# A change to a kernel

A Trainium2 kernel in raw Bass. Each change is traced through the code before it is run; then its result is given, and at the end why.

## The inputs

From the reference program:

~~~python
kernel_name = 'mk_vit_tower_postln_d1_tok_img768_r4_eac02f'
~~~

The reference program's inputs, by name, type and shape:

~~~text
x: float32 [16, 96, 96, 3]
L0_tok_W: float32 [768, 192]
L0_tok_b: float32 [192]
L0_attn_w_qkv: float32 [2304, 192]
L0_attn_w_out: float32 [192, 768]
L0_attn_b_out: float32 [192]
L0_attn_scale: float32 [12]
L0_ffn_Wr: float32 [192, 8]
L0_ffn_br: float32 [8]
L0_ffn_Wgu: float32 [8, 192, 384]
L0_ffn_bgu: float32 [8, 384]
L0_ffn_Wd: float32 [8, 192, 192]
L0_ffn_bd: float32 [8, 192]
~~~

## The kernel

This version passes the check below. Parts that the changes do not touch are left out, as marked.

~~~python
import math
import concourse.bass as bass
from concourse import mybir
from contextlib import ExitStack
D = 192
DA, DB = 128, 64
PD, NC = 768, 6
B, SEQ = 16, 36
T = B * SEQ
TH = T // 2
H, DH = 12, 64
NP = H // 2
# ... lines 13 to 15 left out
IMG = 3
GRP = IMG * SEQ
SIZES = [GRP] * (B // IMG) + [SEQ * (B % IMG)] * (B % IMG > 0)
# ... lines 19 to 24 stand in the diff
ALPHA, LIMIT = 1.702, 7.0
GLU_LIMIT = LIMIT / (1.0 + math.exp(-ALPHA * LIMIT))
MASKED = -2.0 ** 126
C_TOKB, C_BOUT, C_SCALE, C_BR, C_BGU, C_IOTA, C_WR, C_BD = 0, 2, 4, 10, 18, 42, 50, 66
C_SMALL = C_BD + D
TD = 96
# ... lines 31 to 35 left out
def vit_layer(nc, xw_in, w_qkv_a, w_qkv_b, w_out, w_gu_a, w_gu_b, w_down, small, out):
# ... lines 37 to 41 left out
    with ctx:
        def sb(name, shape, dt=f32):
            return ctx.enter_context(nc.sbuf_tensor(name, shape, dt))
# ... lines 45 to 59 left out
        V = reg_x[:, 0:NG * PD].rearrange("p (g n) -> p g n", g=NG)
        reg_q = sb("reg_q", [128, 2 * NP * T])
        qk = reg_q[:, :].rearrange("p (m n) -> p m n", m=2 * NP)
# ... lines 63 to 71 left out
        Pr = reg_p[:, 0:12 * GRP].rearrange("p (k n) -> p k n", k=2)
        PT = reg_p[:, 12 * GRP:24 * GRP].rearrange("p (k n) -> p k n", k=2)
        Pr2 = sb("Pr2", [128, 6 * GRP])
        wout = sb("wout", [128, NP, D])
        sm = sb("sm", [128, C_SMALL])
        hT = sb("hT", [128, 3, T], f32r)
        hb = sb("hb", [128, 2, T])
        rnorm = sb("rnorm", [128, 2, T])
        oT = sb("oT", [128, 2, NP, GRP])
# ... lines 81 to 87 stand in the diff
        zvar = sb("zvar", [128, 2, 3])
        zrstd = sb("zrstd", [128, 2, 3])
        znb = sb("znb", [128, 3])
        ident = sb("ident", [128, 128])
        fold = sb("fold", [128, 128])
        minus_r = sb("minus_r", [128, 128], f32r)
        ident_r = sb("ident_r", [128, 128], f32r)
        onehot = sb("onehot", [128, E * 128], f32r)
# ... lines 96 to 102 stand in the diff
        bup1 = sb("bup1", [128, NT])
        tbo = sb("tbo", [128, 2])
        small_eps = sb("small_eps", [128, 1])
        warm = sb("warm", [128, 1])
        half = sb("half", [128, 1])
        euler = sb("euler", [128, 1])
# ... lines 109 to 115 left out
        lg = sb("lg", [128, 8])
        top = sb("top", [128, 8])
        top_i = sb("top_i", [128, 8], u32)
# ... lines 119 to 125 stand in the diff
        def two(ap):
# ... lines 127 to 132 stand in the diff
        (s_filler, s_fill, s_sel, s_const, s_smprep, s_smhi, s_xhi, s_xlo, s_whi, s_wlod, s_wlop, s_tok, s_hthi, s_htlo, s_hb,
         s_qk, s_sq, s_raw, s_ssq, s_ssk, s_fold, s_root, s_eps0, s_rec0, s_r0, s_nln, s_r, s_v, s_vev, s_qn, s_kn0, s_kn,
         s_s, s_mx, s_sub, s_e, s_sum, s_rinv, s_p, s_pt, s_ptev, s_pv, s_oev, s_op,
         s_st, s_mv, s_ve, s_rstd, s_h1, s_ht, s_h1hi, s_h1lo, s_lgm, s_lg, s_top, s_gap, s_ti, s_idx, s_egap,
         s_rs, s_p1, s_far, s_p2, s_w2, s_wt, s_w2hi, s_w2lo,
         s_gm, s_um, s_bm, s_glu, s_u, s_b, s_act, s_ahi, s_alo, s_alod, s_dn, s_z, s_zd, s_zt, s_zs,
         s_zst, s_zmv, s_zve, s_zrstd, s_znb, s_res) = [
            sem(n) for n in (
                "s_filler s_fill s_sel s_const s_smprep s_smhi s_xhi s_xlo s_whi s_wlod s_wlop s_tok s_hthi s_htlo s_hb "
                "s_qk s_sq s_raw s_ssq s_ssk s_fold s_root s_eps0 s_rec0 s_r0 s_nln s_r s_v s_vev s_qn s_kn0 s_kn "
                "s_s s_mx s_sub s_e s_sum s_rinv s_p s_pt s_ptev s_pv s_oev s_op "
                "s_st s_mv s_ve s_rstd s_h1 s_ht s_h1hi s_h1lo s_lgm s_lg s_top s_gap s_ti s_idx s_egap "
                "s_rs s_p1 s_far s_p2 s_w2 s_wt s_w2hi s_w2lo "
# ... lines 146 to 173 left out
        uses = [("qk", m) for m in range(10)] + [("sum", 0), ("qk", 10), ("qk", 11), ("v", 0), ("v", 1), ("sum", 1)]
        uses += [("v", g) for g in range(2, NG)]
        slot = {use: 2 * (n % 4) for n, use in enumerate(uses)}
        def slot_read(use):
# ... lines 178 to 180 left out
            kind, j = uses[n - 4]
# ... lines 182 to 195 stand in the diff
        def e_bank(n):
# ... lines 197 to 201 left out
        def _(sp):
            for c in range(NC):
                sp.dma_start(xs[:, c], xw_in[c]).then_inc(s_x[c], 16)
                if c == 0:
                    sp.dma_start(sm[:, :], small).then_inc(s_small, 16)
            for k in range(len(pieces)):
# ... lines 208 to 211 left out
                if k == 5:
                    sp.dma_start(wout[:, :, :], w_out).then_inc(s_wo, 16)
            for j in range(6):
                sp.wait_ge(s_res, j + 1)
                sp.dma_start(out[TD * j:TD * j + TD, :], res[0:TD, j, :]).then_inc(s_out, 16)
# ... lines 217 to 225 stand in the diff
                pool.wait_ge(s_sel, n)
                nc.gpsimd.affine_select(out=ap, in_=ap, compare_op=ALU.not_equal, fill=value, base=base,
                                        pattern=pattern, channel_multiplier=1).then_inc(s_sel, 1)
            nc.gpsimd.affine_select(out=ident[:, :], in_=ident[:, :], compare_op=ALU.not_equal, fill=1.0, base=0,
# ... lines 230 to 233 left out
            for i in range(2):
                fill(mask_lf.rearrange("p (a n) -> p a n", a=IMG), -64 * i, [[-1, IMG], [0, SEQ]], 1.0, 3 + 2 * i)
                fill(mask_rf.rearrange("p (h a n) -> p h a n", h=HB, a=IMG), -64 * i, [[0, HB], [-1, IMG], [0, SEQ]],
# ... lines 237 to 240 left out
            def w_lo(k):
# ... lines 242 to 244 left out
                if k in P_WD:
# ... lines 246 to 249 left out
                    nc.gpsimd.tensor_tensor(wd[:, c:c + 4, 192:256], raw[:, :, DA:D], f(wd[:, c:c + 4, 128:192]),
                                            ALU.subtract).then_inc(s_wlop, 1)
                else:
                    dst = piece_dst(k)
                    if k >= 8:
                        pool.wait_ge(s_v, NG)
# ... lines 256 to 265 left out
            def k_norm(g):
                n, o = SIZES[g], OFFS[g]
                kk = qk[:, NP:2 * NP, o:o + n]
# ... lines 269 to 271 left out
                nc.gpsimd.tensor_tensor(kk, kk, rnorm[:, 1:2, o:o + n].to_broadcast([128, NP, n]),
                                        ALU.mult).then_inc(s_kn, 1)
            def probs(u):
                n = SIZES[u // 2]
# ... lines 276 to 279 left out
            def root(g, n, ve, done):
# ... lines 281 to 287 stand in the diff
                pool.wait_ge(s_zve, a + 1)
                nc.gpsimd.tensor_tensor(zrstd[0:TD, a, :], zvar[0:TD, a, :], half[0:TD, :].to_broadcast([TD, 3]),
                                        ALU.pow).then_inc(s_zrstd, 1)
            def act_lo(n):
                pool.wait_ge(s_ahi, n + 1)
                nc.gpsimd.tensor_tensor(acts[:, n % NACT, 1], act_f[:, n % 4], f(acts[:, n % NACT, 0]),
                                        ALU.subtract).then_inc(s_alo, 1)
            pool.wait_ge(s_qn, 1)
            w_lo(6)
            pool.wait_ge(s_kn0, 1)
# ... lines 298 to 326 stand in the diff
                    z_root(0)
            z_root(1)
        @block.scalar
        def _(act):
            def x_hi(c):
                act.wait_ge(s_x[c], 16)
                nc.scalar.activation(xw[:, c, 0, :], xs[:, c, :], ACT.Copy).then_inc(s_xhi, 1)
            def w_hi(k):
                act.wait_ge(*arrival(k))
                raw = raw_piece(k)
                if k in P_WD:
                    c = 4 * P_WD.index(k)
                    dst = wd[:, c:c + 4, 0:D]
                    raw = raw.rearrange("p (c n) -> p c n", c=4)
                else:
                    dst = piece_dst(k)[:, 0, :]
                    if k >= 8:
                        act.wait_ge(s_v, NG)
                nc.scalar.activation(dst, raw, ACT.Copy).then_inc(s_whi, 1)
            act.wait_ge(s_small, 16)
            nc.scalar.activation(small_hi[:, :], sm[:, C_WR:C_SMALL], ACT.Copy).then_inc(s_smhi, 1)
# ... lines 348 to 351 left out
            for t in range(2):
                act.wait_ge(s_tok, t + 1)
                nc.scalar.activation(two(hT[:, t]), halves(4 + 2 * t), ACT.Identity,
                                     bias=sm[:, C_TOKB + t:C_TOKB + t + 1]).then_inc(s_hthi, 1)
# ... lines 356 to 362 left out
            def square(m):
                act.wait_ge(s_qk, m + 1)
                if 4 <= m % NP:
                    act.wait_ge(s_ssk if m >= NP else s_ssq, m % NP - 3)
# ... lines 367 to 369 left out
                nc.scalar.activation(two(dst), halves(slot["qk", m]), ACT.Square).then_inc(s_sq, 1)
            def root(t):
                act.wait_ge(s_fold, t + 1)
                nc.scalar.activation(two(rnorm[:, t]), halves(slot["sum", t]), ACT.Sqrt).then_inc(s_root, 1)
            def first_root(t):
                act.wait_ge(s_rec0, t + 1)
                nc.scalar.activation(rnorm[:, t, 0:GRP], rnorm[:, t, 0:GRP], ACT.Sqrt).then_inc(s_r0, 1)
# ... lines 377 to 380 left out
            def norm_exp(t):
                act.wait_ge(s_nln, t + 1)
                nc.scalar.activation(rnorm[:, t, GRP:T], rnorm[:, t, GRP:T], ACT.Exp, scale=-0.5).then_inc(s_r, 1)
            def v_evac(g):
# ... lines 385 to 388 left out
                nc.scalar.activation(V[0:n, g].rearrange("p (a n) -> p a n", a=2),
                                     ps[0:n, slot["v", g]:slot["v", g] + 2, 0:PD // 2], ACT.Copy).then_inc(s_vev, 1)
# ... lines 391 to 395 left out
            nc.scalar.activation(warm[:, :], sm[:, C_SCALE:C_SCALE + 1], ACT.Sqrt)
            act.wait_ge(s_const, 1)
            root(0)
# ... lines 399 to 403 left out
            root(1)
# ... lines 405 to 410 left out
            def exps(u):
                n = SIZES[u // 2]
# ... lines 413 to 416 left out
                nc.scalar.activation(probabilities(u)[0:n, 0:6 * n].rearrange("p (b n) -> p b n", b=2),
                                     ps[0:n, b:b + 2, 0:HB * n], ACT.Exp).then_inc(s_e, 1)
            def pt_evac(u):
                n = SIZES[u // 2]
                act.wait_ge(s_pt, u + 1)
                if u >= 2:
                    act.wait_ge(s_pv, u - 1)
                nc.scalar.activation(PT[0:n, u % 2, 0:6 * n].rearrange("p (b n) -> p b n", b=2),
                                     ps[0:n, 4:6, 0:HB * n], ACT.Copy).then_inc(s_ptev, 1)
            def o_evac(u):
# ... lines 427 to 445 stand in the diff
                    act.wait_ge(s_w2, 2 * g)
                nc.scalar.activation(rt[0:n, 0:2], top_i[0:n, 0:2], ACT.Copy).then_inc(s_idx, 1)
                act.wait_ge(s_idx, g + 1)
                for j in range(2):
                    nc.scalar.activation(far[0:n, j, :], iota, ACT.Abs, bias=rt[0:n, j:j + 1], scale=-1.0)\
                        .then_inc(s_far, 1)
                act.wait_ge(s_p1, g + 1)
# ... lines 453 to 468 stand in the diff
                act.wait_ge(s_gm, n + 1)
                if n >= 4:
                    act.wait_ge(s_act, n - 3)
                nc.scalar.activation(glu[:, n % 4], ps[:, e_bank(n), 0:TH], ACT.Gelu_apprx_sigmoid,
                                     bias=sm[:, cg:cg + 1]).then_inc(s_glu, 1)
            def act_hi(n):
                act.wait_ge(s_act, n + 1)
                if n >= NACT:
                    act.wait_ge(s_dn, n - NACT + 1)
                nc.scalar.activation(acts[:, n % NACT, 0], act_f[:, n % 4], ACT.Copy).then_inc(s_ahi, 1)
# ... lines 479 to 483 left out
            def z_copy(a):
# ... lines 485 to 487 left out
                nc.scalar.activation(zT[:, 0], ps[:, ACC, 0:TH], ACT.Copy).then_inc(s_z, 1)
            def z_evac():
                act.wait_ge(s_zt, 1)
                nc.scalar.activation(zs[0:TD, 0:2, :], ps[0:TD, z_bank(0), 0:2 * D].rearrange("p (i n) -> p i n", i=2),
                                     ACT.Copy).then_inc(s_zs, 1)
# ... lines 493 to 507 stand in the diff
                if k >= 6:
# ... lines 509 to 551 stand in the diff
                    z_evac()
# ... lines 553 to 557 left out
        def _(dve):
# ... lines 559 to 569 left out
            nc.vector.reciprocal(inv_scale[:, :], sm[:, C_SCALE:C_SCALE + NP]).then_inc(s_smprep, 1)
            nc.vector.tensor_scalar_add(bup1[:, :], sm[:, C_BGU:C_BGU + 2 * NT].rearrange(
                "p (s u k) -> p s u k", s=NPAIR, u=2)[:, :, 1], 1.0).then_inc(s_smprep, 1)
            nc.vector.tensor_tensor(tbo[:, :], sm[:, C_TOKB:C_TOKB + 2], sm[:, C_BOUT:C_BOUT + 2],
                                    ALU.add).then_inc(s_smprep, 1)
            dve.wait_ge(s_smhi, 1)
            nc.vector.tensor_tensor(small_lo[:, :], sm[:, C_WR:C_SMALL], f(small_hi[:, :]),
# ... lines 577 to 583 left out
            nc.vector.scalar_tensor_tensor(out=two(hT[:, 2]), in0=halves(4), scalar=sm[:, C_TOKB:C_TOKB + 1],
                                           in1=two(f(hT[:, 0])), op0=ALU.add, op1=ALU.subtract).then_inc(s_htlo, 1)
            dve.wait_ge(s_hthi, 2)
            nc.vector.scalar_tensor_tensor(out=two(hT[up, 1]), in0=ps[up, 6:8, 0:TH],
                                           scalar=sm[up, C_TOKB + 1:C_TOKB + 2], in1=two(f(hT[up, 1])),
# ... lines 589 to 594 left out
            nc.vector.tensor_copy(mask_r[:, :], mask_rf).then_inc(s_const, 1)
            def raw(m):
                dve.wait_ge(s_sq, m + 1)
                if m < NP:
                    nc.vector.tensor_scalar(two(qk[:, m]), halves(slot["qk", m]), inv_scale[:, m:m + 1], None,
                                            ALU.mult).then_inc(s_raw, 1)
                else:
                    nc.vector.tensor_copy(two(qk[:, m]), halves(slot["qk", m])).then_inc(s_raw, 1)
# ... lines 603 to 609 left out
            def first_norm(t):
                dve.wait_ge(s_root, t + 1)
                nc.vector.tensor_scalar_add(rnorm[:, t, 0:GRP], rnorm[:, t, 0:GRP], NORM_EPS).then_inc(s_eps0, 1)
                dve.wait_ge(s_eps0, t + 1)
                nc.vector.reciprocal(rnorm[:, t, 0:GRP], rnorm[:, t, 0:GRP]).then_inc(s_rec0, 1)
            def q_norm(g):
                n, o = SIZES[g], OFFS[g]
                qq = qk[:, 0:NP, o:o + n]
                if g == 0:
                    dve.wait_ge(s_r0, 1)
                    dve.wait_ge(s_raw, NP)
# ... lines 621 to 638 left out
            for m in range(1, 12):
                raw(m)
                if m < NP:
# ... lines 642 to 650 left out
            def row_max(u):
                n = SIZES[u // 2]
# ... lines 653 to 656 left out
                nc.vector.reduce_max(mx_r[0:n, u % 2, :].rearrange("p (b h) -> p b h", b=2),
                                     ps[0:n, b:b + 2, 0:HB * n].rearrange("p b (h j) -> p b h j", h=HB),
                                     X).then_inc(s_mx, 1)
            def sum_recip(u):
                n = SIZES[u // 2]
# ... lines 662 to 669 left out
            def statistics(g, src, st_done, mv_done, ve_done):
# ... lines 671 to 673 left out
                nc.vector.bn_aggr(mv[0:n, :], stats[0:n, :]).then_inc(mv_done, 1)
# ... lines 675 to 687 stand in the diff
                nc.vector.tensor_scalar(h1[0:n, g % 2, 0:D], ps[0:n, L_BANK, 0:D], mv[0:n, 0:1], rstd[0:n, 0:1],
                                        ALU.subtract, ALU.mult).then_inc(s_h1, 1)
# ... lines 690 to 708 stand in the diff
                if g >= 1:
                    dve.wait_ge(s_w2, 2 * g)
                nc.vector.tensor_scalar(rt[0:n, 2:3], top[0:n, 1:2], top[0:n, 0:1], None, ALU.subtract)\
# ... lines 712 to 727 stand in the diff
                dve.wait_ge(s_um, n + 1)
                if n >= 4:
                    dve.wait_ge(s_act, n - 3)
                nc.vector.tensor_scalar(upw[:, n % 4], ps[:, e_bank(n) + 1, 0:TH], bup1[:, c:c + 1], LIMIT + 1,
                                        ALU.add, ALU.min).then_inc(s_u, 1)
# ... lines 733 to 737 left out
            def expert_in(n):
                up_in(n)
# ... lines 740 to 748 left out
            def act_lo(n):
                dve.wait_ge(s_ahi, n + 1)
                nc.vector.tensor_tensor(acts[:, n % NACT, 1], act_f[:, n % 4], f(acts[:, n % NACT, 0]),
                                        ALU.subtract).then_inc(s_alod, 1)
# ... lines 753 to 757 left out
            def z_tile(a, i):
                if a == 0:
                    return zs[0:TD, i, :]
                return ps[0:TD, z_bank(1) + i // 2, D * (i % 2):D * (i % 2) + D]
# ... lines 762 to 778 left out
            row_max(0)
# ... lines 780 to 850 stand in the diff
                    expert_act(n - 1)
                if n < NT + 4:
                    up_in(n)
                    weigh(n - 1)
# ... lines 855 to 862 stand in the diff
                    ln2_stats(0, n - NT - 6)
# ... lines 864 to 869 left out
            act_lo(2 * NT - 2)
            act_lo(2 * NT - 1)
# ... lines 872 to 877 left out
        def _(pe):
# ... lines 879 to 885 stand in the diff
            for t in range(2):
# ... lines 887 to 889 left out
            for c in range(1, NC):
                hi, lo = xw[:, c, 0], xw[:, c, 1]
                pe.wait_ge(s_xhi, c)
                for t in range(2):
                    for wx, px in ((hi, hi), (hi, lo), (lo, hi)):
                        if t == 0 and wx is hi and px is lo:
                            pe.wait_ge(s_xlo, c)
                        for a in range(2):
                            last = mm(ps[:, 4 + 2 * t + a, 0:TH], wx[:, T + 128 * t:T + 128 * t + 128],
                                      px[:, TH * a:TH * a + TH], start=False,
                                      stop=(c == NC - 1 and wx is lo))
                    if c == NC - 1:
                        last.then_inc(s_tok, 1)
            def wide(bank, w_a, w_b, x, a):
                cols = slice(TH * a, TH * a + TH)
                out_ap = ps[:, bank, 0:TH]
                mm(out_ap, w_a(0), x[:, 0, cols], start=True, stop=False)
                mm(out_ap, w_a(1), x[:, 0, cols], start=False, stop=False)
                mm(out_ap, w_a(0), x[:, 2, cols], start=False, stop=False)
                mm(out_ap, w_b(0), x[:, 1, cols], start=False, stop=False)
                return mm(out_ap, w_b(1), x[:, 1, cols], start=False, stop=True)
            def first_qk():
# ... lines 912 to 924 left out
                for k in range(2):
                    for a in range(2):
                        last = mm(ps[:, a, 0:TH], wb[:, k, 0:128], hT[:, 1, TH * a:TH * a + TH], start=False,
                                  stop=(k == 1))
                last.then_inc(s_qk, 1)
            def qk_unit(m):
# ... lines 931 to 936 left out
                if slot_read(("qk", m)):
                    pe.wait_ge(*slot_read(("qk", m)))
                for a in range(2):
                    last = wide(slot["qk", m] + a, lambda k: wqkv[:, s, 0, k, cols],
                                lambda k: wqkv[:, s, 1, k, cols], hT, a)
                last.then_inc(s_qk, 1)
            def norm_sum(t):
# ... lines 944 to 946 left out
                for a in range(2):
                    last = mm(ps[:, slot["sum", t] + a, 0:TH], fold[:, :], ss[:, t, TH * a:TH * a + TH],
                              start=True, stop=True)
                last.then_inc(s_fold, 1)
            def v_proj(g):
# ... lines 952 to 956 left out
                for a in range(2):
                    cols = slice(PD // 2 * a, PD // 2 * (a + 1))
                    out_ap = ps[0:n, slot["v", g] + a, 0:PD // 2]
# ... lines 960 to 963 left out
                    last = mm(out_ap, hT[:, 1, tok], wqkv[:, 2, 1, 1, cols], start=False, stop=True)
                last.then_inc(s_v, 1)
# ... lines 966 to 977 left out
            def scores(u):
# ... lines 979 to 997 left out
                for m in range(3):
                    for i in range(2):
                        r = slice(64 * i, 64 * i + 64)
                        last = mm(ps[0:n, b + i, m * n:(m + 1) * n], qk[r, 3 * j + m, o:o + n],
                                  qk[r, NP + 3 * j + m, o:o + n], start=False, stop=False, skip_group_check=True)
                last.then_inc(s_s, 1)
            def subtract_max(u):
                n = SIZES[u // 2]
                b = s_bank(u)
                pe.wait_ge(s_mx, u + 1)
                for i in range(2):
                    last = mm(ps[0:n, b + i, 0:HB * n], minus_r[0:n, 0:n],
                              mx_r[0:n, u % 2, HB * i:HB * i + HB].unsqueeze(2).to_broadcast([n, HB, n]),
                              start=False, stop=True, skip_group_check=True)
                last.then_inc(s_sub, 1)
            def p_transpose(u):
                n = SIZES[u // 2]
                if u == 0:
                    pe.wait_ge(s_vev, NG - 1)
                else:
                    pe.wait_ge(s_ptev, u)
                pe.wait_ge(s_p, u + 1)
                for i in range(2):
                    for m in range(3):
                        last = nc.tensor.transpose(ps[0:n, 4 + i, m * n:(m + 1) * n],
                                                   probabilities(u)[0:n, (3 * i + m) * n:(3 * i + m + 1) * n], ident[0:n, 0:n])
                last.then_inc(s_pt, 1)
            def weighted(u):
                g, j = divmod(u, 2)
                n = SIZES[g]
                pe.wait_ge(s_ptev, u + 1)
                if u == 0:
# ... lines 1030 to 1039 stand in the diff
                        last = mm(ps[64 * i:64 * i + 64, O_BANK, m * n:(m + 1) * n], V[0:n, g, c:c + 64],
# ... lines 1041 to 1097 stand in the diff
                b = e_bank(n)
                if n == 0:
# ... lines 1100 to 1106 stand in the diff
                if place(n) - 2 == Z0_AT:
                    pe.wait_ge(s_zs, 2)
                for u in range(2):
                    if back:
                        pe.wait_ge((s_glu, s_u)[u], back[0] + 1)
                    part = slice(384 * u + 128 * k, 384 * u + 128 * k + 128)
                    last = wide(b + u, lambda j: wgu[:, gu_place(s), 0, j, part],
                                lambda j: wgu[:, gu_place(s), 1, j, part], h1T, a)
                    last.then_inc((s_gm, s_um)[u], 1)
            def spread(n):
                a, c = divmod(n, NT)
# ... lines 1118 to 1129 stand in the diff
            def expert(n):
                gate_up(n)
                spread(n)
# ... lines 1133 to 1141 stand in the diff
                mm(ps[:, ACC, 0:TH], ident_r[:, :], h1T[:, 0, cols], start=True, stop=False, skip_group_check=True)
                mm(ps[:, ACC, 0:TH], ident_r[:, :], h1T[:, 2, cols], start=False, stop=False, skip_group_check=True)
                mm(ps[:, ACC + 1, 0:TH], ident_r[:, :], h1T[:, 1, cols], start=True, stop=False, skip_group_check=True)
                for part in (bd_hi, bd_lo):
                    mm(ps[:, ACC, 0:TH], part[:, 0:DA], w2T[:, cols], start=False, stop=False, skip_group_check=True)
                    mm(ps[0:64, ACC + 1, 0:TH], part[:, DA:D], w2T[:, cols], start=False, stop=False,
# ... lines 1148 to 1161 left out
            def z_tiles(a):
# ... lines 1163 to 1171 left out
                for i in range(3):
                    o = D * (i % 2)
                    tok = slice(TD * i, TD * i + TD)
                    nc.tensor.transpose(ps[0:TD, b + i // 2, o:o + DA], zT[:, 0, tok], ident[:, :])
                    last = mm(ps[0:TD, b + i // 2, o + DA:o + D], zT[:, 1, tok], fold[:, 0:DB], start=True, stop=True)
                last.then_inc(s_zt, 1)
            scores(0)
            v_proj(4)
            for k in range(0, NU):
                subtract_max(k)
                if k + 1 < NU:
# ... lines 1183 to 1185 left out
                if k >= 3:
# ... lines 1187 to 1239 stand in the diff
            down(6)
            for n in range(10, 2 * NT):
                if n == NT + 4:
                    residual(1)
                    spread(n - 1)
# ... lines 1245 to 1252 stand in the diff
                    down(n - 4)
# ... lines 1254 to 1256 left out
def kernel(x, L0_tok_W, L0_tok_b, L0_attn_w_qkv, L0_attn_w_out, L0_attn_b_out, L0_attn_scale, L0_ffn_Wr, L0_ffn_br,
# ... lines 1258 to 1265 left out
    w_tok = arr(L0_tok_W).reshape(NC, 128, D)
    xw = np.concatenate([xT, w_tok, w_tok[:, :, DA:]], axis=2)
    wqkvT = arr(L0_attn_w_qkv).T.reshape(D, 3, PD).transpose(1, 0, 2)
    w_outT = arr(L0_attn_w_out).T.reshape(NC, 128, D).transpose(1, 0, 2)
    def tiles(a):
# ... lines 1271 to 1273 left out
        rest = a[..., DA:].transpose(0, 1, 3, 2, 4).reshape(lead, NPAIR, 2, 2 * DB)
        return np.concatenate([full, rest], axis=3).reshape(lead, NPAIR, 6 * 128)
    w_gu = tiles(arr(L0_ffn_Wgu).transpose(1, 0, 2).reshape(D, E * 2 * FI)).transpose(1, 0, 2)
    b_gu = tiles(arr(L0_ffn_bgu).reshape(1, E * 2 * FI)).reshape(NPAIR * 6, 128).T
    wd = arr(L0_ffn_Wd).reshape(NPAIR, 2, FI, D)
    wd = np.concatenate([wd[:, :, :DA].reshape(NPAIR, 2 * DA, D), wd[:, :, DA:].reshape(NPAIR, 2 * DB, D)], axis=1)
    wd = wd.reshape(3, 4, 128, D).transpose(0, 2, 1, 3).reshape(3, 128, 4 * D)
    small = np.zeros((128, C_SMALL), np.float32)
    for col, vec in ((C_TOKB, arr(L0_tok_b)), (C_BOUT, arr(L0_attn_b_out))):
        small[:, col] = vec[:DA]
        small[:DB, col + 1] = small[DB:, col + 1] = vec[DA:]
    small[:, C_SCALE:C_SCALE + NP] = np.repeat(arr(L0_attn_scale).reshape(NP, 2).T, DH, axis=0)
    small[:, C_BR:C_BR + E] = arr(L0_ffn_br)
# ... lines 1287 to 1298 left out
        aps.append(nc.dram_tensor(name, a.shape, mybir.dt.float32, kind="ExternalInput").ap())
# ... lines 1300 to 1303 left out
~~~

## The check

Each version is built for the chip and then run in the instruction-level simulator with its race detector on. The run must end, and the outputs must be finite and agree with the reference within bounds. A version can fail by a data race, a semaphore race, a deadlock, NaN or inf, wrong values, a read of memory that it has not written, or a refusal by the build. The simulator fills memory that was never written with NaN and refuses most reads of bytes that still belong to an earlier tile.

## Change 1, to the kernel above

~~~diff
--- before.py
+++ after.py
@@ -19,6 +19,10 @@
 OFFS = [GRP * g for g in range(len(SIZES))]
 NG = len(SIZES)
 NU = 2 * NG
+TSIZES = [GRP, GRP, GRP, 124, 128]
+TOFFS = [0, GRP, 2 * GRP, 3 * GRP, 3 * GRP + 124]
+NTT = len(TSIZES)
+LATE = 3
 BANK = 512
 HB = 3
 LN_EPS, NORM_EPS = 1e-5, 1e-8
@@ -81,7 +85,9 @@
         onehot_f = oT[:, :, :, :].rearrange("p a m n -> p (a m n)")[:, 0:E * 128]
         mask_lf = rnorm[:, 0, 0:GRP]
         mask_rf = rnorm[:, 1, 0:HB * GRP]
-        h1 = sb("h1", [128, 2, D + DB])
+        reg_h = sb("reg_h", [128, 2 * (D + DB)])
+        h1 = reg_h[:, :].rearrange("p (a n) -> p a n", a=2)
+        filler = reg_h[:, 0:BANK // 2].bitcast(bf16)
         w2T = sb("w2T", [128, T], f32r)
         zstats = sb("zstats", [128, 3, 6])
         zmv = sb("zmv", [128, 2, 3, 2])
@@ -96,7 +102,6 @@
         small_hi = sb("small_hi", [128, 16 + D], f32r)
         small_lo = sb("small_lo", [128, 16 + D], f32r)
         bd_hi, bd_lo = small_hi[:, 16:16 + D], small_lo[:, 16:16 + D]
-        filler = sb("filler", [128, BANK], bf16)
         mask_l = sb("mask_l", [128, GRP], bf16)
         mask_r = sb("mask_r", [128, HB * GRP], bf16)
         inv_scale = sb("inv_scale", [128, NP])
@@ -119,7 +124,7 @@
         rt = sb("rt", [128, 8])
         far = sb("far", [128, 2, 8])
         p2 = sb("p2", [128, 2])
-        w2 = sb("w2", [128, 128])
+        w2 = sb("w2", [128, 3, 128])
         ps = ctx.enter_context(nc.psum_tensor("ps", [128, 8, BANK], f32))
         def halves(bank):
             return ps[:, bank:bank + 2, 0:TH]
@@ -127,6 +132,17 @@
             return ap.rearrange("p (a n) -> p a n", a=2)
         def probabilities(u):
             return (Pr[:, 0], Pr[:, 1], Pr2)[u % 3]
+        def o_tiles(g):
+            if g < LATE:
+                return oT[:, g % 2, :, 0:SIZES[g]]
+            o = OFFS[g] - OFFS[LATE]
+            return qk[:, NP:2 * NP, o:o + SIZES[g]]
+        def o_stationary(i, m):
+            if i < LATE:
+                return oT[:, i % 2, m, 0:TSIZES[i]]
+            o = TOFFS[i] - TOFFS[LATE]
+            return qk[:, NP + m, o:o + TSIZES[i]]
+        W_BATCH = [(0, 1, 2), (3, 4)]
         s_x = [sem(f"s_x{i}") for i in range(NC)]
         s_piece = [sem(f"s_piece{i}") for i in range(17)]
         (s_small, s_wo, s_out) = [sem(n) for n in ("s_small", "s_wo", "s_out")]
@@ -182,14 +198,14 @@
             return {"qk": s_raw, "sum": s_root, "v": s_vev}[kind], j + 1
         def s_bank(u):
             return 2 * (u % 2)
-        O_BANK, W_COL = 6, HB * GRP
-        L_BANK, HT_COL, LG_COL = 7, 0, W_COL + GRP
+        O_BANK = 6
+        L_BANK, HT_COL, LG_COL = 7, 0, 500
         ACC = 4
         B_BANK = O_BANK
         def ht_bank(g):
             return O_BANK if g < 4 else L_BANK
-        def wt_bank(g):
-            return O_BANK if g == 2 else L_BANK
+        def wt_bank(b):
+            return (O_BANK, L_BANK)[b]
         def place(n):
             return n if n < Z0_AT else n + 1
         Z0_AT = NT + 4
@@ -217,9 +233,9 @@
             sp.wait_ge(s_out, 16 * 6)
         @block.gpsimd
         def _(pool):
-            nc.gpsimd.memset(filler[:, :], 0.0).then_inc(s_filler, 1)
+            nc.gpsimd.memset(filler, 0.0).then_inc(s_filler, 1)
             for t, value in ((ident[:, :], 0.0), (fold[:, :], 0.0), (onehot_f, 0.0), (mask_lf, 0.0),
-                             (half[:, :], -0.5), (euler[:, :], math.e), (w2[:, :], 0.0), (mask_rf, MASKED)):
+                             (half[:, :], -0.5), (euler[:, :], math.e), (w2[:, :, :], 0.0), (mask_rf, MASKED)):
                 nc.gpsimd.memset(t, value).then_inc(s_fill, 1)
             pool.wait_ge(s_fill, 8)
             def fill(ap, base, pattern, value, n):
@@ -281,7 +297,7 @@
                 pool.wait_ge(ve, g + 1)
                 nc.gpsimd.tensor_tensor(rstd[0:n, :], var_e[0:n, :], half[0:n, :], ALU.pow).then_inc(done, 1)
             def gap_exp(g):
-                n = SIZES[g]
+                n = TSIZES[g]
                 pool.wait_ge(s_gap, g + 1)
                 nc.gpsimd.tensor_tensor(rt[0:n, 3:4], euler[0:n, :], rt[0:n, 2:3], ALU.pow).then_inc(s_egap, 1)
             def z_root(a):
@@ -298,29 +314,29 @@
             w_lo(7)
             k_norm(1)
             for k in range(0, NU):
-                if k >= 5 and k % 2 == 1:
-                    root(k // 2 - 2, SIZES[k // 2 - 2], s_ve, s_rstd)
+                if k >= 6 and k % 2 == 0:
+                    root(k // 2 - 3, TSIZES[k // 2 - 3], s_ve, s_rstd)
                 probs(k)
                 if k in (0, 2, 4, 6):
                     k_norm(2 + k // 2)
-                if k >= 7 and k % 2 == 1:
-                    gap_exp(k // 2 - 3)
+                if k >= 8 and k % 2 == 0:
+                    gap_exp(k // 2 - 4)
                 if k in (1, 3, 5):
                     w_lo(8 + k // 2)
                 if k >= 7:
                     w_lo(k + 4)
+            gap_exp(2)
+            root(3, TSIZES[3], s_ve, s_rstd)
             w_lo(16)
-            root(4, SIZES[4], s_ve, s_rstd)
-            gap_exp(3)
-            root(5, SIZES[5], s_ve, s_rstd)
+            root(4, TSIZES[4], s_ve, s_rstd)
             act_lo(0)
             act_lo(1)
             act_lo(2)
             act_lo(3)
+            gap_exp(3)
+            act_lo(4)
             gap_exp(4)
-            act_lo(4)
             act_lo(5)
-            gap_exp(5)
             for n in range(6, LAST_LO):
                 act_lo(n)
                 if n == NT + 8:
@@ -427,19 +443,19 @@
                 g, j = divmod(u, 2)
                 n = SIZES[g]
                 act.wait_ge(s_pv, u + 1)
-                if g >= 2:
-                    act.wait_ge(s_op, g - 1)
-                nc.scalar.activation(oT[:, g % 2, 3 * j:3 * j + 3, 0:n],
+                if g == 2:
+                    act.wait_ge(s_op, 1)
+                nc.scalar.activation(o_tiles(g)[:, 3 * j:3 * j + 3, :],
                                      ps[:, O_BANK, 0:HB * n].rearrange("p (m n) -> p m n", m=3), ACT.Copy)\
                     .then_inc(s_oev, 1)
             def h1_evac(g):
-                n, o = SIZES[g], OFFS[g]
+                n, o = TSIZES[g], TOFFS[g]
                 act.wait_ge(s_ht, g + 1)
                 nc.scalar.activation(h1T[:, 0:2, o:o + n],
                                      ps[:, ht_bank(g), HT_COL:HT_COL + 2 * n].rearrange("p (k n) -> p k n", k=2),
                                      ACT.Copy).then_inc(s_h1hi, 1)
             def choose(g):
-                n = SIZES[g]
+                n = TSIZES[g]
                 iota = sm[0:n, C_IOTA:C_IOTA + 8]
                 act.wait_ge(s_ti, g + 1)
                 if g >= 1:
@@ -453,16 +469,17 @@
                 nc.scalar.activation(p2[0:n, :], rt[0:n, 4:6], ACT.Copy, scale=rt[0:n, 3:4]).then_inc(s_p2, 1)
                 act.wait_ge(s_far, 2 * g + 2)
                 act.wait_ge(s_p2, g + 1)
-                if g >= 1:
-                    act.wait_ge(s_wt, g)
+                if g >= 3:
+                    act.wait_ge(s_wt, g - 2)
                 for j, prob in enumerate((rt[0:n, 4:6], p2[0:n, :])):
-                    nc.scalar.activation(w2[0:n, 0:64].rearrange("p (a e) -> p a e", a=2)[:, :, 8 * j:8 * j + 8],
+                    nc.scalar.activation(w2[0:n, g % 3, 0:64].rearrange("p (a e) -> p a e", a=2)[:, :, 8 * j:8 * j + 8],
                                          far[0:n, j:j + 1, :].to_broadcast([n, 2, 8]), ACT.Relu,
                                          bias=prob[:, 0:1], scale=prob[:, 1:2]).then_inc(s_w2, 1)
-            def w2_hi(g):
-                n, o = SIZES[g], OFFS[g]
-                act.wait_ge(s_wt, g + 1)
-                nc.scalar.activation(w2T[:, o:o + n], ps[:, wt_bank(g), W_COL:W_COL + n], ACT.Copy).then_inc(s_w2hi, 1)
+            def w2_hi(b):
+                first, last = W_BATCH[b][0], W_BATCH[b][-1]
+                o, n = TOFFS[first], TOFFS[last] + TSIZES[last] - TOFFS[first]
+                act.wait_ge(s_wt, last + 1)
+                nc.scalar.activation(w2T[:, o:o + n], ps[:, wt_bank(b), 0:n], ACT.Copy).then_inc(s_w2hi, 1)
             def expert(n):
                 c = n % NT
                 cg = C_BGU + 6 * (c // 3) + c % 3
@@ -493,15 +510,13 @@
                 nc.scalar.activation(zs[0:TD, 2, :], ps[0:TD, z_bank(0) + 1, 0:D], ACT.Copy).then_inc(s_zs, 1)
             for k in range(0, NU):
                 exps(k)
-                if k in (9, 11):
-                    w2_hi(k // 2 - 4)
                 if k >= 3:
                     o_evac(k - 3)
                 if k >= 2:
                     pt_evac(k - 2)
-                if k >= 6 and k % 2 == 0:
+                if k >= 7 and k % 2 == 1:
                     h1_evac(k // 2 - 3)
-                if k >= 8 and k % 2 == 0:
+                if k >= 9 and k % 2 == 1:
                     choose(k // 2 - 4)
                 if k in (0, 2, 4):
                     w_hi(8 + k // 2)
@@ -509,43 +524,38 @@
                     w_hi(k + 5)
             o_evac(9)
             pt_evac(10)
-            h1_evac(3)
+            o_evac(10)
+            pt_evac(11)
             choose(2)
             expert(0)
-            o_evac(10)
-            pt_evac(11)
+            o_evac(11)
             expert(1)
-            o_evac(11)
+            h1_evac(3)
+            w2_hi(0)
+            expert(2)
+            expert(3)
+            act_hi(0)
+            act_hi(1)
             h1_evac(4)
-            expert(2)
-            w2_hi(2)
-            choose(3)
-            act_hi(0)
-            expert(3)
-            act_hi(1)
-            h1_evac(5)
             act_hi(2)
             expert(4)
             act_hi(3)
             expert(5)
+            choose(3)
             act_hi(4)
             expert(6)
+            choose(4)
             act_hi(5)
-            w2_hi(3)
-            choose(4)
             expert(7)
             act_hi(6)
+            w2_hi(1)
             expert(8)
             act_hi(7)
-            w2_hi(4)
-            choose(5)
             for n in range(9, 2 * NT):
                 expert(n)
                 if n == NT + 4:
                     act_hi(n - 1)
                 act_hi(n if n >= NT + 4 else n - 1)
-                if n == 10:
-                    w2_hi(5)
                 if n == NT + 2:
                     z_copy(0)
                 if n == NT + 3:
@@ -675,13 +685,13 @@
                 dve.wait_ge(mv_done, g + 1)
                 nc.vector.tensor_scalar_add(var_e[0:n, :], mv[0:n, 1:2], LN_EPS).then_inc(ve_done, 1)
             def ln1_stats(g):
-                n = SIZES[g]
+                n = TSIZES[g]
                 dve.wait_ge(s_op, g + 1)
                 if g >= 1:
                     dve.wait_ge(s_h1, 2 * g)
                 statistics(g, ps[0:n, L_BANK, 0:D], s_st, s_mv, s_ve)
             def ln1(g):
-                n = SIZES[g]
+                n = TSIZES[g]
                 dve.wait_ge(s_rstd, g + 1)
                 if g >= 2:
                     dve.wait_ge(s_ht, g - 1)
@@ -690,19 +700,21 @@
                 nc.vector.tensor_scalar(h1[0:n, g % 2, D:D + DB], ps[0:n, L_BANK, DA:D], mv[0:n, 0:1], rstd[0:n, 0:1],
                                         ALU.subtract, ALU.mult).then_inc(s_h1, 1)
             def h1_lo(g):
-                n, o = SIZES[g], OFFS[g]
+                n, o = TSIZES[g], TOFFS[g]
                 dve.wait_ge(s_h1hi, g + 1)
                 nc.vector.tensor_tensor(h1T[:, 2, o:o + n], ps[:, ht_bank(g), HT_COL:HT_COL + n], f(h1T[:, 0, o:o + n]),
                                         ALU.subtract).then_inc(s_h1lo, 1)
                 nc.vector.tensor_tensor(h1T[up, 1, o:o + n], ps[up, ht_bank(g), HT_COL + n:HT_COL + 2 * n],
                                         f(h1T[up, 1, o:o + n]), ALU.subtract).then_inc(s_h1lo, 1)
             def read_logits(g):
-                n = SIZES[g]
+                n = TSIZES[g]
                 dve.wait_ge(s_lgm, g + 1)
-                nc.vector.tensor_tensor(lg[0:n, :], ps[0:n, ht_bank(g), LG_COL:LG_COL + 8], sm[0:n, C_BR:C_BR + 8],
+                if g >= 1:
+                    dve.wait_ge(s_ti, g)
+                nc.vector.tensor_tensor(lg[0:n, :], ps[0:n, O_BANK if g < LATE else L_BANK, LG_COL:LG_COL + 8], sm[0:n, C_BR:C_BR + 8],
                                         ALU.add).then_inc(s_lg, 1)
             def rank(g):
-                n = SIZES[g]
+                n = TSIZES[g]
                 dve.wait_ge(s_lg, g + 1)
                 nc.vector.max(top[0:n, :], lg[0:n, :]).then_inc(s_top, 1)
                 dve.wait_ge(s_top, g + 1)
@@ -712,16 +724,17 @@
                     .then_inc(s_gap, 1)
                 nc.vector.max_index(top_i[0:n, :], top[0:n, :], lg[0:n, :]).then_inc(s_ti, 1)
             def router_weights(g):
-                n = SIZES[g]
+                n = TSIZES[g]
                 dve.wait_ge(s_egap, g + 1)
                 nc.vector.tensor_scalar(rt[0:n, 6:7], rt[0:n, 3:4], 1.0, None, ALU.add).then_inc(s_rs, 1)
                 nc.vector.tensor_scalar(rt[0:n, 7:8], rt[0:n, 3:4], -1.0, -1.0, ALU.mult, ALU.add).then_inc(s_rs, 1)
                 dve.wait_ge(s_rs, 2 * g + 2)
                 nc.vector.reciprocal(rt[0:n, 4:6], rt[0:n, 6:8]).then_inc(s_p1, 1)
-            def w2_lo(g):
-                n, o = SIZES[g], OFFS[g]
-                dve.wait_ge(s_w2hi, g + 1)
-                nc.vector.tensor_tensor(w2T[32:48, o:o + n], ps[32:48, wt_bank(g), W_COL:W_COL + n],
+            def w2_lo(b):
+                first, last = W_BATCH[b][0], W_BATCH[b][-1]
+                o, n = TOFFS[first], TOFFS[last] + TSIZES[last] - TOFFS[first]
+                dve.wait_ge(s_w2hi, b + 1)
+                nc.vector.tensor_tensor(w2T[32:48, o:o + n], ps[32:48, wt_bank(b), 0:n],
                                         f(w2T[32:48, o:o + n]), ALU.subtract).then_inc(s_w2lo, 1)
             def up_in(n):
                 c = n % NT
@@ -780,71 +793,66 @@
             v_evac(4)
             q_norm(1)
             for k in range(0, NU):
-                if k >= 5 and k % 2 == 1:
-                    ln1_stats(k // 2 - 2)
+                if k >= 6 and k % 2 == 0:
+                    ln1_stats(k // 2 - 3)
                 if k + 1 < NU:
                     row_max(k + 1)
-                if k >= 5 and k % 2 == 1:
-                    ln1(k // 2 - 2)
+                if k >= 6 and k % 2 == 0:
+                    ln1(k // 2 - 3)
                 if k in (1, 3, 5, 7):
                     q_norm(k // 2 + 2)
                 sum_recip(k)
                 if k == 0:
                     v_evac(5)
-                if k in (9, 11):
-                    w2_lo(k // 2 - 4)
+                if k >= 8 and k % 2 == 0:
+                    read_logits(k // 2 - 4)
+                    rank(k // 2 - 4)
+                if k >= 9 and k % 2 == 1:
+                    router_weights(k // 2 - 4)
                 if k >= 7 and k % 2 == 1:
-                    read_logits(k // 2 - 3)
-                    rank(k // 2 - 3)
-                if k >= 8 and k % 2 == 0:
-                    router_weights(k // 2 - 4)
-                if k >= 6 and k % 2 == 0:
                     h1_lo(k // 2 - 3)
+            read_logits(2)
+            rank(2)
+            ln1_stats(3)
+            ln1(3)
             router_weights(2)
+            up_in(0)
+            up_in(1)
             h1_lo(3)
             ln1_stats(4)
+            w2_lo(0)
+            up_in(2)
             ln1(4)
-            up_in(0)
-            read_logits(3)
-            rank(3)
-            up_in(1)
-            router_weights(3)
-            h1_lo(4)
-            up_in(2)
-            w2_lo(2)
-            ln1_stats(5)
             weigh(0)
             expert_act(0)
-            ln1(5)
             up_in(3)
             weigh(1)
             expert_act(1)
             weigh(2)
             expert_act(2)
-            h1_lo(5)
+            h1_lo(4)
             up_in(4)
             weigh(3)
             expert_act(3)
+            read_logits(3)
+            rank(3)
             read_logits(4)
-            rank(4)
             up_in(5)
             weigh(4)
             expert_act(4)
-            router_weights(4)
-            read_logits(5)
+            router_weights(3)
             up_in(6)
             weigh(5)
             expert_act(5)
-            w2_lo(3)
-            rank(5)
+            rank(4)
+            router_weights(4)
             up_in(7)
             weigh(6)
             expert_act(6)
-            router_weights(5)
+            w2_lo(1)
             up_in(8)
             weigh(7)
             expert_act(7)
-            w2_lo(4)
             for n in range(9, 2 * NT):
                 if n == NT + 4:
                     weigh(n - 1)
@@ -855,8 +863,6 @@
                     expert_act(n - 1)
                 else:
                     expert_in(n)
-                if n == 10:
-                    w2_lo(5)
                 if n == NT + 2:
                     z_tail(0)
                 if NT + 6 <= n < NT + 9:
@@ -879,7 +885,7 @@
             mm = nc.tensor.matmul
             def keep_warm(n):
                 for _ in range(n):
-                    mm(ps[:, 3, :], filler[:, 0:128], filler[:, :], start=True, stop=True)
+                    mm(ps[:, 3, :], filler[:, 0:128], filler, start=True, stop=True)
             pe.wait_ge(s_filler, 1)
             keep_warm(8)
             pe.wait_ge(s_x[0], 16)
@@ -1030,10 +1036,10 @@
                     pe.wait_ge(s_vev, NG)
                 else:
                     pe.wait_ge(s_oev, u)
-                if u >= 4 and u % 2 == 0:
-                    pe.wait_ge(s_h1lo, u - 2)
-                if u >= 5 and u % 2 == 1:
-                    pe.wait_ge(s_lg, (u - 3) // 2)
+                if u in (5, 7, 9):
+                    pe.wait_ge(s_h1lo, u - 3)
+                if u in (6, 8, 10):
+                    pe.wait_ge(s_lg, u // 2 - 2)
                 for m in range(3):
                     for i in range(2):
                         c = 128 * (3 * j + m) + 64 * i
@@ -1041,57 +1047,51 @@
                                   PT[0:n, u % 2, (3 * i + m) * n:(3 * i + m + 1) * n], start=True, stop=True)
                 last.then_inc(s_pv, 1)
             def project(g):
-                n, o = SIZES[g], OFFS[g]
-                pe.wait_ge(s_oev, 2 * g + 2)
+                n, o = TSIZES[g], TOFFS[g]
+                pe.wait_ge(s_oev, (2, 4, 6, 10, 12)[g])
                 if g == 0:
                     pe.wait_ge(s_wo, 16)
                     pe.wait_ge(s_hb, 2)
                 else:
                     pe.wait_ge(s_h1, 2 * g)
-                if g >= 3:
-                    pe.wait_ge(s_w2lo, g - 2)
-                if g == 5:
-                    pe.wait_ge(s_h1lo, 10)
                 tok = slice(o, o + n)
                 for m in range(NP):
-                    mm(ps[0:n, L_BANK, 0:D], oT[:, g % 2, m, 0:n], wout[:, m, :], start=(m == 0), stop=False,
+                    mm(ps[0:n, L_BANK, 0:D], o_stationary(g, m), wout[:, m, :], start=(m == 0), stop=False,
                        skip_group_check=True)
                 mm(ps[0:n, L_BANK, 0:DA], hb[:, 0, tok], ident[:, :], start=False, stop=False, skip_group_check=True)
                 mm(ps[0:n, L_BANK, DA:D], hb[:, 1, tok], ident[:, 0:DB], start=False, stop=True,
                    skip_group_check=True).then_inc(s_op, 1)
             def h1_transpose(g):
-                n = SIZES[g]
-                pe.wait_ge(s_oev, min(2 * g + 4, NU))
+                n = TSIZES[g]
+                pe.wait_ge(s_oev, 2 * g + 5 if g < LATE else NU)
                 pe.wait_ge(s_h1, 2 * g + 2)
                 nc.tensor.transpose(ps[:, ht_bank(g), HT_COL:HT_COL + n], h1[0:n, g % 2, 0:DA], ident[0:n, 0:n])
                 nc.tensor.transpose(ps[:, ht_bank(g), HT_COL + n:HT_COL + 2 * n], h1[0:n, g % 2, DA:D + DB],
                                     ident[0:n, 0:n]).then_inc(s_ht, 1)
             def logits(g):
-                n, o = SIZES[g], OFFS[g]
+                n, o = TSIZES[g], TOFFS[g]
                 tok = slice(o, o + n)
-                pe.wait_ge(s_h1lo, 2 * (g + 1) if g < 4 else 2 * NG)
-                if g < 4:
-                    pe.wait_ge(s_oev, 2 * g + 5)
+                pe.wait_ge(s_h1lo, 2 * (g + 1) if g < LATE else 2 * NTT)
+                if g < LATE:
+                    pe.wait_ge(s_oev, 2 * g + 6)
                 else:
                     pe.wait_ge(s_lg, g)
-                out_ap = ps[0:n, ht_bank(g), LG_COL:LG_COL + 8]
+                bank = O_BANK if g < LATE else L_BANK
+                out_ap = ps[0:n, bank, LG_COL:LG_COL + 8]
                 a_hi, a_lo, b_hi, b_lo = small_hi[:, 0:8], small_lo[:, 0:8], small_hi[:, 8:16], small_lo[:, 8:16]
                 mm(out_ap, h1T[:, 0, tok], a_hi, start=True, stop=False, skip_group_check=True)
                 mm(out_ap, h1T[:, 0, tok], a_lo, start=False, stop=False, skip_group_check=True)
                 mm(out_ap, h1T[:, 2, tok], a_hi, start=False, stop=False, skip_group_check=True)
                 mm(out_ap, h1T[:, 1, tok], b_hi, start=False, stop=False, skip_group_check=True)
                 mm(out_ap, h1T[:, 1, tok], b_lo, start=False, stop=True, skip_group_check=True).then_inc(s_lgm, 1)
-            def w_transpose(g):
-                n = SIZES[g]
-                pe.wait_ge(s_w2, 2 * g + 2)
-                if g < 2:
-                    pe.wait_ge(s_h1, 2 * g + 6)
-                elif g == 2:
-                    pe.wait_ge(s_oev, NU)
-                else:
-                    pe.wait_ge(s_lg, NG)
-                    pe.wait_ge(s_w2lo, g)
-                nc.tensor.transpose(ps[:, wt_bank(g), W_COL:W_COL + n], w2[0:n, :], ident[0:n, 0:n]).then_inc(s_wt, 1)
+            def w_transpose(b):
+                pe.wait_ge(s_h1lo, 8 if b == 0 else 2 * NTT)
+                pe.wait_ge(s_lg, W_BATCH[b][-1] + 1)
+                for g in W_BATCH[b]:
+                    n, c = TSIZES[g], TOFFS[g] - TOFFS[W_BATCH[b][0]]
+                    pe.wait_ge(s_w2, 2 * g + 2)
+                    nc.tensor.transpose(ps[:, wt_bank(b), c:c + n], w2[0:n, g % 3, :], ident[0:n, 0:n])\
+                        .then_inc(s_wt, 1)
             def gate_up(n):
                 a, c = divmod(n, NT)
                 s, k = divmod(c, 3)
@@ -1100,7 +1100,7 @@
                     pe.wait_ge(s_e, NU)
                     pe.wait_ge(s_h1lo, 6)
                 if n == NT:
-                    pe.wait_ge(s_h1lo, 2 * NG)
+                    pe.wait_ge(s_h1lo, 2 * NTT)
                 if a == 0 and k == 0:
                     pe.wait_ge(*lo_done(P_GU[s][1]))
                 back = [q for q in range(2 * NT) if place(q) == place(n) - 2]
@@ -1118,12 +1118,11 @@
                 s, k = divmod(c, 3)
                 if n == 0:
                     pe.wait_ge(s_oev, NU)
-                    pe.wait_ge(s_lg, 4)
-                    pe.wait_ge(s_w2lo, 3)
+                    pe.wait_ge(s_w2lo, 1)
                 else:
                     pe.wait_ge(s_b, n)
                 if n == NT:
-                    pe.wait_ge(s_w2lo, NG)
+                    pe.wait_ge(s_w2lo, 2)
                 first = 256 * s + (0, 128, 64)[k]
                 mm(ps[:, B_BANK, 0:TH], onehot[:, first:first + 128], w2T[:, TH * a:TH * a + TH], start=True, stop=True)\
                     .then_inc(s_bm, 1)
@@ -1133,9 +1132,9 @@
             def residual(a):
                 if a == 0:
                     pe.wait_ge(s_ptev, NU)
-                    pe.wait_ge(s_w2lo, 3)
-                else:
-                    pe.wait_ge(s_w2lo, NG)
+                    pe.wait_ge(s_w2lo, 1)
+                else:
+                    pe.wait_ge(s_w2lo, 2)
                     pe.wait_ge(s_z, 1)
                     pe.wait_ge(s_zd, 1)
                 cols = slice(TH * a, TH * a + TH)
@@ -1187,53 +1186,49 @@
                     weighted(k - 3)
                 if k >= 2:
                     p_transpose(k - 2)
-                if k in (9, 11):
-                    w_transpose(k // 2 - 4)
                 if k >= 7 and k % 2 == 1:
-                    logits(k // 2 - 3)
-                if k >= 6 and k % 2 == 0:
                     h1_transpose(k // 2 - 3)
-                if k >= 4 and k % 2 == 0:
+                if k in (5, 7, 9):
                     project(k // 2 - 2)
+                if k >= 8 and k % 2 == 0:
+                    logits(k // 2 - 4)
             weighted(9)
             p_transpose(10)
+            logits(2)
+            project(3)
+            weighted(10)
+            p_transpose(11)
+            gate_up(0)
+            weighted(11)
+            gate_up(1)
             h1_transpose(3)
             project(4)
-            gate_up(0)
-            weighted(10)
-            p_transpose(11)
-            logits(3)
-            gate_up(1)
-            weighted(11)
-            h1_transpose(4)
+            w_transpose(0)
             gate_up(2)
-            w_transpose(2)
-            project(5)
             spread(0)
             gate_up(3)
             spread(1)
             residual(0)
             spread(2)
-            h1_transpose(5)
+            h1_transpose(4)
             gate_up(4)
             spread(3)
             down(0)
+            logits(3)
             logits(4)
             gate_up(5)
             spread(4)
             down(1)
-            logits(5)
             gate_up(6)
             spread(5)
             down(2)
-            w_transpose(3)
             gate_up(7)
             spread(6)
             down(3)
+            w_transpose(1)
             gate_up(8)
             spread(7)
             down(4)
-            w_transpose(4)
             gate_up(9)
             spread(8)
             down(5)
@@ -1245,8 +1240,6 @@
                     z_tiles(0)
                 gate_up(n)
                 spread(n - 1 if n < NT + 4 else n)
-                if n == 10:
-                    w_transpose(5)
                 if n < NT + 3:
                     down(n - 3)
                 elif n > NT + 3:
~~~

### Trace

1. Hunks in order:
- Constants: TSIZES, TOFFS, NTT, LATE. Attention groups stay as SIZES; LN1, router and h1 now use five tiles.
- `reg_h` holds `h1` and, by bitcast, `filler`; the old `filler` goes; `w2` gets three slots.
- `o_tiles` and `o_stationary` put late groups in the K half of `qk`; W_BATCH added.
- PSUM: LG_COL 500, W_COL gone, `wt_bank` takes a batch.
- Pool: memsets; `root` and `gap_exp` by tile and later.
- ACT: `o_evac`, `h1_evac`, `choose`, `w2_hi`, order.
- DVE: LN1, logits, rank, `w2_lo`, order; wait s_ti added.
- PE: waits of `weighted`, `project`, `h1_transpose`, `logits`, `w_transpose`, `gate_up`, `spread`, `residual`, order.

2. Sizes. SIZES = 108×5, 36; NG 6, NU 12, T 576. TSIZES sum to 576; TOFFS 0, 108, 216, 324, 448. All at most 128, legal partitions. Space: `filler` gave 1024 B per partition, `w2` takes 1024 B more. No net growth.

3. `filler = reg_h[:, 0:BANK // 2].bitcast(bf16)` is 256 words, 512 bf16, exactly `h1` slot 0. Can ln1(0) overwrite it during `keep_warm`? The warm matmuls precede project(0) on PE, matmuls complete in program order, and ln1(0) follows s_op. Closed. `pool.wait_ge(s_fill, 8)` still counts eight memsets, and `w2[:, :, :]` zeroes all three slots for the unwritten columns.

4. Attention output. Groups 3, 4, 5 go to `qk[:, NP:2 * NP, ...]` at 0, 108, 216. Tile 3 reads 0:124, which is group 3 plus 16 columns of group 4, so units 6 to 9: project waits s_oev 10. Tile 4 reads 124:252, s_oev 12. Both match (2, 4, 6, 10, 12). Does scores still need those K columns? They are tokens 0 to 251, groups 0 to 2, units 0 to 5; o_evac(6) waits s_pv 7, and weighted(6) follows those scores on PE. K columns of group 3 start at 324, beyond 252. Closed. `if g == 2: act.wait_ge(s_op, 1)` guards the single reuse of an oT slot.

5. Could another buffer alias the K half while project(4) still reads it? Lines 63 to 71 are left out. Besides the waits for the piece itself, `w_hi` and `w_lo` for k >= 8 wait at most on s_v, which would be too weak for a reg_q destination even in the passing code, so weights are not there. Whether glu, upw or act_f sit there is not printed; no printed line places any of them in the K half.

6. Bank 6. PE order: weighted(4), h1_transpose(0) [s_oev 5], weighted(5) [s_h1lo 2], logits(0) [s_oev 6], weighted(6) [s_lg 1]. Middle: h1_transpose(1) s_oev 7, weighted(7) s_h1lo 4, logits(1) s_oev 8, weighted(8) s_lg 2. Last: h1_transpose(2) s_oev 9, weighted(9) s_h1lo 6, logits(2) s_oev 10, weighted(10) s_lg 3, weighted(11) s_oev 11, h1_transpose(3) s_oev 12, w_transpose(0) s_h1lo 8 and s_lg 3, spread(0) s_w2lo 1. Each new writer waits for the last reader; ACT and DVE reads of h1 are ordered by s_h1hi. Columns: transposes up to 248, W batch 324, logits 500:508, all inside 512.

7. Bank 7. project(g) waits s_h1 2g; h1_transpose(4) waits s_h1 10, columns 0:256; logits(3) waits s_h1lo 10 and s_lg 3, logits(4) s_lg 4, w_transpose(1) s_lg 5, columns 0:252. No accumulation group is open when another `first_mm` clears the bank's bits, which the Trainium skill's PSUM page warns of. Closed.

8. Small buffers. Is `lg` overwritten while max_index(3) reads it, since read_logits(4) directly follows rank(3)? The VectorE page says DRAIN is no ordering fence; the added `dve.wait_ge(s_ti, g)` closes it. top_i and rt: rank(g) waits s_w2 2g, so choose(g-1) is finished; gap_exp(g) follows s_gap. `w2` slot: choose(3) waits s_wt 1, choose(4) waits s_wt 2, with five increments in all from transposes; w2_hi waits 3 and 5. `h1` slots: ln1(g) waits s_ht g-1. mv and rstd: stats wait s_h1 2g.

9. Consumers of h1T and w2T. gate_up with a = 0 reads tokens 0:288, tiles 0 to 2, s_h1lo 6; a = 1 waits 10. Batch 0 writes w2T 0:324, batch 1 writes 324:576; spread(0) and residual(0) wait s_w2lo 1, spread(NT) and residual(1) wait 2. Values agree.

10. Deadlock in the loop? DVE k=6 stats0 needs project(0), PE k=5, with s_oev 2 from ACT k=4. h1_transpose(0) at PE k=7 needs ln1(0), DVE k=6, and root(0), Pool k=6. h1_lo(0) DVE k=7 frees weighted(5) at PE k=8. rank(1), DVE k=10, needs choose(0), ACT k=9, which needs router_weights(0), DVE k=9, and gap_exp(0), Pool k=8 after rank(0). weighted(9) needs h1_lo(2), DVE k=11 after router_weights(1), fed by Pool k=10. No cycle.

11. Tail. logits(2) → rank(2) → gap_exp(2) → root(3) → ln1(3) → router_weights(2) → choose(2), ahead of expert(0). gate_up(0), weighted(11), o_evac(11), h1_transpose(3), h1_evac(3) after expert(1), h1_lo(3) after up_in(1), w_transpose(0), w2_hi(0), w2_lo(0), then gate_up(2). project(4) feeds stats4, root(4) on Pool before act_lo(0), then ln1(4) before weigh(0). h1_transpose(4) after spread(2) needs weigh(1); h1_evac(4) follows act_hi(1); h1_lo(4) follows expert_act(2). logits(4) needs read_logits(3), after expert_act(3). choose(3) after expert(5) needs router_weights(3), before up_in(6), and gap_exp(3), after act_lo(3), fed by act_hi(3). choose(4) needs gap_exp(4) after act_lo(4), fed by act_hi(4), earlier on ACT. w_transpose(1) follows, then w2_hi(1) after act_hi(6). Everything advances.

12. `statistics(g, src, ...)` uses `n`, bound in lines 671 to 673, which are left out and unchanged. Were it the group size, tile 3 would write var_e on 108 rows while `root(3, TSIZES[3], ...)` reads 124, a read of unwritten bytes. Were it taken from `src`, it follows the new tiles. The signature passes `src` already cut to 0:n, which favours the latter, but the deciding line is not printed. sm rows 108 to 127 at C_IOTA and C_BR are filled in `small[:, ...]` style for C_BR; the iota line is not printed.

13. Weighing. No printed line fails. The riskiest new access is o_evac writing live `qk` storage, closed by `act.wait_ge(s_pv, u + 1)` behind the scores in PE order. The remaining risks are the hidden row count in `statistics` and a hidden alias of reg_q. The forecast is a pass.

Verdict before the run: it passes the check (chance of passing: 77 in 100).

### Result

The version passed the check.

## Why change 1 passed

A near version failed with a data race:

~~~text
RaceCondition: Single-core race (core 0)
WRITE(lg) without proper synchronization with prior op READ(lg) which is DVE instruction #162, but this WRITE is only synchronized with DVE instructions through #160.
Prior Instruction I-1110 : DVE MaxIndex out=[dt.uint32@top_i_set:[[8, 124], [1, 8]]] in=[dt.float32@top_set:[[8, 124], [1, 8]], dt.float32@lg_set:[[8, 124], [1, 8]]]  update:S[s_ti]++1
Current Instruction I-1112 : DVE TensorTensor wait:S[s_lgm]>=5 out=[dt.float32@lg_set:[[8, 128], [1, 8]]] in=[dt.float32@ps_set+4084:[[4096, 128], [1, 8]], dt.float32@sm_set+10:[[258, 128], [1, 8]]] op=AluOpType.add  update:S[s_lg]++1
  F
~~~

From that version to this one:

~~~diff
--- before.py
+++ after.py
@@ -710,4 +710,6 @@
                 n = TSIZES[g]
                 dve.wait_ge(s_lgm, g + 1)
+                if g >= 1:
+                    dve.wait_ge(s_ti, g)
                 nc.vector.tensor_tensor(lg[0:n, :], ps[0:n, O_BANK if g < LATE else L_BANK, LG_COL:LG_COL + 8], sm[0:n, C_BR:C_BR + 8],
                                         ALU.add).then_inc(s_lg, 1)
~~~

The place that the near version shows to break is the single `lg` buffer. The new DVE order puts `read_logits(4)` directly after `rank(3)`, whose last instruction is `nc.vector.max_index(top_i[0:n, :], top[0:n, :], lg[0:n, :]).then_inc(s_ti, 1)`. `read_logits(4)` overwrites `lg`, and its other wait, `dve.wait_ge(s_lgm, g + 1)`, covers the logits matmuls on PE and what they waited for, which does not include the max_index of tile 3. `if g >= 1: dve.wait_ge(s_ti, g)` makes it wait for s_ti 4, the completion of max_index of tile 3.

The near version lacks only those two lines. Its message names that pair: I-1110, MaxIndex reading `lg` over 124 partitions (tile 3), and I-1112, TensorTensor writing 128 partitions (tile 4), with `wait:S[s_lgm]>=5`. The write was synchronized only through DVE instruction #160, while the read is #162.

The rule comes from the message: the checker does not take DVE queue order as ordering a later write behind an earlier read. The VectorE page supports caution, since DRAIN does not make a same-engine read-after-write safe.

In the old order `rank(4)` stood between `read_logits(4)` and `read_logits(5)`, but `read_logits(5)` came before `rank(5)`, with experts' work between. `read_logits(4)` followed `rank(3)` at a distance, after several DVE instructions with waits of their own.

The trace in hindsight. The forecast was right. Step 8 decided it: it picked out `read_logits(4)` directly after `rank(3)` and closed it with the wait on s_ti, the exact pair in the near version's message. Step 13 ranks another access first: "The riskiest new access is o_evac writing live `qk` storage". No run shown tests that ranking; the only access shown to fail without its guard is the write of `lg`. Step 8 cites the DRAIN rule, which the Trainium skill measures for read-after-write, for a write-after-read. Steps 5 and 12 rested on left-out lines: the aliasing of reg_q and the `n` inside `statistics`. The pass settles both for the checker: no race on the K half, and no unwritten variance rows read. Nothing here was run on a chip.

To carry over. When reordering places the rewrite of a single-slot buffer directly after its last reader on the same DVE queue, look for a wait on that reader's own semaphore or an explicit drain; the wait on the new data's producer does not cover it where what that producer waited for does not include the reader.
